# A change to a kernel

A Trainium2 kernel in raw Bass. Each change is traced through the code before it is run; then its result is given, and at the end why.

## The inputs

From the reference program:

~~~python
kernel_name = 'mk_hybrid_d2_jaxref_r8_1127d9'
~~~

The reference program's inputs, by name, type and shape:

~~~text
L0_attn_a_resid_pre: float32 [8, 256, 256]
L0_attn_a_Wq: float32 [2048, 256]
L0_attn_a_Wk: float32 [2048, 256]
L0_attn_a_Wv: float32 [2048, 256]
L0_attn_a_Wo: float32 [256, 2048]
L0_attn_b_attn_norm_w: float32 [256]
L0_attn_b_Wq: float32 [256, 256]
L0_attn_b_Wk: float32 [256, 256]
L0_attn_b_Wv: float32 [256, 256]
L0_attn_b_Wg: float32 [256, 256]
L0_attn_b_Wo: float32 [256, 256]
L0_attn_b_conv_wq: float32 [256, 4]
L0_attn_b_conv_wk: float32 [256, 4]
L0_attn_b_conv_wv: float32 [256, 4]
L0_attn_b_gnorm_w: float32 [32]
L0_attn_b_mlp_norm_w: float32 [256]
L0_attn_b_W_gate: float32 [256, 704]
L0_attn_b_W_down: float32 [352, 256]
L0_ffn_router_w: float32 [16, 256]
L0_ffn_w_gate: float32 [16, 256, 176]
L0_ffn_w_up: float32 [16, 256, 176]
L0_ffn_w_down: float32 [16, 176, 256]
L0_ffn_sh_gate: float32 [256, 704]
L0_ffn_sh_up: float32 [256, 704]
L0_ffn_sh_down: float32 [704, 256]
L0_ffn_sh_gate_w: float32 [256, 1]
L1_attn_a_Wq: float32 [2048, 256]
L1_attn_a_Wk: float32 [2048, 256]
L1_attn_a_Wv: float32 [2048, 256]
L1_attn_a_Wg: float32 [2048, 256]
L1_attn_a_Wo: float32 [256, 2048]
L1_attn_a_Ws1: float32 [16, 256]
L1_attn_a_Ws2: float32 [1024, 16]
L1_attn_a_bs2: float32 [1024]
L1_attn_a_g_norm_weight: float32 [128]
L1_attn_b_norm_w: float32 [256]
L1_attn_b_select_proj_w: float32 [256, 256]
L1_attn_b_select_proj_b: float32 [256]
L1_attn_b_select_gate: float32 [256]
L1_attn_b_x_proj_w: float32 [384, 256]
L1_attn_b_dt_proj_w: float32 [256, 128]
L1_attn_b_dt_proj_b: float32 [256]
L1_attn_b_A_log: float32 [256, 128]
L1_attn_b_D_param: float32 [256]
L1_attn_b_out_proj_w: float32 [256, 256]
L1_ffn_gate_w: float32 [8, 256]
L1_ffn_w1: float32 [8, 176, 256]
L1_ffn_w2: float32 [8, 256, 176]
L1_ffn_w3: float32 [8, 176, 256]
L1_ffn_sw1: float32 [352, 256]
L1_ffn_sw2: float32 [256, 352]
L1_ffn_sw3: float32 [352, 256]
~~~

## The kernel

This version passes the check below. Parts that the changes do not touch are left out, as marked.

~~~python
from contextlib import ExitStack
import numpy as np
import concourse.bass as bass
from concourse import mybir
F32 = mybir.dt.float32
BF16 = mybir.dt.bfloat16
ALU = mybir.AluOpType
ACT = mybir.ActivationFunctionType
AX = mybir.AxisListType.X
P = 128
B, S, D = 8, 256, 256
KC = D // P
TILES = B * S // P
CHUNKS = 4
CT = TILES // CHUNKS
N = CT * P
# ... lines 17 to 25 left out
    def wait(self, carrier=None):
# ... lines 27 to 37 left out
        sb = lambda name, shape, dt=F32: ctx.enter_context(nc.sbuf_tensor(name, shape, dt))
# ... lines 39 to 46 left out
        self.ident = sb("ident", [P, P])
        self.identb = sb("identb", [P, P], BF16)
        self.xn = sb("xn", [P, CT, D])
# ... lines 50 to 62 left out
def dve_stats(nc, sh, dve, c, new, chain, var_ready, rstd_ready):
    for j in range(CT):
        chain.mark(nc.vector.bn_stats(sh.bn[:, j, :], new[:, j, :]))
    chain.wait(carrier=sh.scratch[:, :])
# ... lines 67 to 69 left out
    nc.vector.tensor_scalar(sh.var_eps[:, :], sh.moments[:, :, 1], LN_EPS, None, ALU.add).then_inc(var_ready, 1)
# ... lines 71 to 79 left out
        last = nc.vector.tensor_scalar(sh.xn[:, j, :], sh.x[:, bass.ds(c * CT + j, 1), :],
                                       sh.mean[:, bass.ds(c * CT + j, 1)],
                                       sh.rstd[:, bass.ds(c * CT + j, 1)],
                                       ALU.subtract, ALU.mult)
    last.then_inc(xn_ready, 1)
def pe_features(nc, src, ident, banks, done):
    for kc in range(KC):
        for j in range(CT):
            last = nc.tensor.transpose(banks[kc][:, j * P:(j + 1) * P],
                                       src[:, j, kc * P:(kc + 1) * P], ident[:, :])
        last.then_inc(done, 1)
def dve_add_residual(nc, sh, dve, c, out, out_used, kept):
    dve.wait_ge(kept, c)
    nc.vector.tensor_tensor(sh.fresh[:, :, :], sh.x[:, tiles(c), :], out[:, :, :], ALU.add).then_inc(out_used, 1)
# ... lines 94 to 117 left out
def load_block(nc, sh):
# ... lines 119 to 123 left out
    with nc.Block() as block:
# ... lines 125 to 130 left out
        def _(pool):
            nc.gpsimd.memset(sh.minus_half[:, :], -0.5).then_inc(cleared, 1)
            nc.gpsimd.memset(sh.ident[:, :], 0.0).then_inc(cleared, 1)
# ... lines 134 to 154 left out
def l0_attention_block(nc, sh):
# ... lines 156 to 168 left out
    inv_ready, probs_ready, turned = s("inv_ready"), s("probs_ready"), s("turned")
# ... lines 170 to 172 left out
    with ExitStack() as ctx:
        sb = lambda name, shape, dt=F32: ctx.enter_context(nc.sbuf_tensor(f"a0_{name}", shape, dt))
        ps = lambda name, shape: ctx.enter_context(nc.psum_tensor(f"a0_{name}", shape, F32))
# ... lines 176 to 193 left out
        def _(sp):
            def load_w(h, i):
                sp.dma_start(w[:, i, :, :, :].rearrange("p a k m -> p (a k m)"),
                             d["a0_w"][bass.ds(h, 1), :, 0:3 * D].rearrange("a p m -> (a p) m")).then_inc(w_in[i], 16)
            def load_wo(h, i):
                sp.dma_start(wo[:, i, :],
                             d["a0_w"][bass.ds(h, 1), :, 3 * D:4 * D].rearrange("a p m -> (a p) m")).then_inc(wo_in[i], 16)
            stream(sp, H, [(v_done, load_w), (wo_done, load_wo)])
        @block.tensor
        def _(pe):
# ... lines 204 to 232 left out
            def turn(c, k2, i):
                n = c * H + 2 * k2 + i
                for b in range(SEQS):
# ... lines 236 to 239 left out
                    last.then_inc(turned, 1)
# ... lines 241 to 291 left out
        def _(act):
            act.dma_start(bias[:, :, :], d["a0_bias"]).then_inc(bias_in, 16)
            def take_qkv(c, k2, i):
# ... lines 295 to 297 left out
                nc.scalar.activation(q[:, :], qb[:, :], ACT.Copy, scale=SCALE).then_inc(q_ready, 1)
                act.wait_ge(k_done, n + 1)
                nc.scalar.activation(k[:, :], kb[:, :], ACT.Copy).then_inc(k_ready, 1)
            def take_v(c, k2, i):
                n = c * H + 2 * k2 + i
                act.wait_ge(v_done, n + 1)
                nc.scalar.activation(v[:, i, :, :].rearrange("p j e -> p (j e)"), vb[:, :], ACT.Copy).then_inc(v_ready, 1)
# ... lines 305 to 315 left out
            def take_probsT(c, k2, i):
                act.wait_ge(turned, 2 * (c * H + 2 * k2 + i) + 2)
                nc.scalar.activation(probsT[:, 1, :], score[:, 1, 0:CAUSAL], ACT.Copy).then_inc(probsT_ready[1], 1)
            with act.Fori(0, CHUNKS) as c:
                act.wait_ge(xT_banked, 2 * c + 1)
                nc.scalar.activation(sh.xT[:, 0, :], qb[:, :], ACT.Copy).then_inc(xT_ready, 1)
# ... lines 322 to 336 left out
        def _(pool):
            with pool.Fori(0, CHUNKS) as c:
                with pool.Fori(0, H) as h:
                    n = c * H + h
                    for b in range(SEQS):
                        pool.wait_ge(inv_ready, 2 * n + b + 1)
                        pool.wait_ge(turned, 2 * n)
# ... lines 344 to 352 left out
        def _(dve):
# ... lines 354 to 356 left out
            with dve.Fori(0, CHUNKS) as c:
# ... lines 358 to 361 left out
                with dve.Fori(0, H // 2) as k2:
                    for i in range(2):
# ... lines 364 to 384 left out
                        dve.wait_ge(turned, 2 * n + 1)
# ... lines 386 to 393 left out
def ffn_block(nc, sh, tag, weights, router, sel, experts, top, n_tiles, gated):
    R = experts + 1
# ... lines 396 to 411 left out
    with ExitStack() as ctx:
        sb = lambda name, shape, dt=F32: ctx.enter_context(nc.sbuf_tensor(f"{tag}_{name}", shape, dt))
        ps = lambda name, shape, dt=F32: ctx.enter_context(nc.psum_tensor(f"{tag}_{name}", shape, dt))
# ... lines 415 to 437 left out
        turned = bcast[1][:, 0:N // 2].bitcast(BF16)
        block = ctx.enter_context(nc.Block())
        @block.sync
        def _(sp):
            sp.dma_start(rt[:, :, :], router).then_inc(rt_in, 16)
            def load_gate_up(t, i):
                sp.dma_start(gu[:, i, :, :, :].rearrange("p g k m -> p (g k m)"),
                             weights[bass.ds(t, 1), :, 0:2 * KC * P].rearrange("a p m -> (a p) m")).then_inc(w_gu_in[i], 16)
# ... lines 446 to 514 left out
        def _(act):
# ... lines 516 to 524 left out
            with act.Fori(0, CHUNKS) as c:
                act.wait_ge(xT_banked, 2 * c + 1)
                nc.scalar.activation(sh.xT[:, 0, :], gate[0][:, :], ACT.Copy).then_inc(xT_ready, 1)
                act.wait_ge(shifted, c + 1)
                nc.scalar.activation(exps[:, :, :], logit[:, :, :], ACT.Exp).then_inc(exps_done, 1)
# ... lines 530 to 545 left out
        def _(dve):
# ... lines 547 to 562 left out
            with dve.Fori(0, CHUNKS) as c:
# ... lines 564 to 576 left out
                link(nc.vector.tensor_reduce(total[:, :], exps[:, :, 0:E], AX, ALU.add))
# ... lines 578 to 582 left out
                if gated:
                    link(nc.vector.tensor_reduce(total[:, :], best[:, :, 0:top], AX, ALU.add))
# ... lines 585 to 591 left out
                if gated:
                    link(nc.vector.tensor_tensor(share[:, :, 0:E], share[:, :, 0:E], wide(inv[:, :], E), ALU.mult))
                    link(nc.vector.tensor_scalar(left[:, 0, :, E], exps[:, :, E], 1.0, None, ALU.add))
# ... lines 595 to 601 left out
                nc.vector.tensor_copy(shares[:, :], turned).then_inc(shares_ready, 1)
# ... lines 603 to 611 left out
def retention_block(nc, sh):
    d = sh.dram
    H, DK, TAPS, EPS, MT = 8, 32, 4, 1e-5, 3
    HT = H // KC
# ... lines 616 to 629 left out
    with ExitStack() as ctx:
        sb = lambda name, shape, dt=F32: ctx.enter_context(nc.sbuf_tensor(f"rt_{name}", shape, dt))
        ps = lambda name: ctx.enter_context(nc.psum_tensor(f"rt_{name}", [P, 2, N], F32))
# ... lines 633 to 638 left out
        decay = sb("decay", [P, H, S])
# ... lines 640 to 647 left out
        turned = sb("turned", [P, 2, KC, N])
# ... lines 649 to 656 left out
        A, Bk, C, E = ps("A"), ps("B"), ps("C"), ps("D")
        block = ctx.enter_context(nc.Block())
        flat = lambda t: t.rearrange("p j e -> p (j e)")
        token = lambda bank: bank[:, :, :].rearrange("p a t -> p (a t)").rearrange("p (j e) -> p j e", j=CT)
        @block.sync
        def _(sp):
            for t, name, in_ in ((cols, "rt_cols", 0), (wqkvg, "rt_wqkvg", 1), (swap, "rt_swap", 2),
                                 (rope, "rt_rope", 3), (decay, "rt_decay", 4)):
                sp.dma_start(t[:], d[name]).then_inc(w_in[in_], 16)
        @block.tensor
        def _(pe):
            def turn(src, bank, done):
                pe_features(nc, src, sh.ident, (bank[:, 0, :], bank[:, 1, :]), done)
            for in_ in w_in:
                pe.wait_ge(in_, 16)
            with pe.Fori(0, CHUNKS) as c:
# ... lines 673 to 677 left out
                for a, bank in enumerate((Bk, C, E)):
                    for m in range(KC):
                        for kc in range(KC):
                            last = nc.tensor.matmul(bank[:, m, :], wqkvg[:, a, kc, m * P:(m + 1) * P], sh.xT[:, kc, :],
# ... lines 682 to 688 left out
                for a, bank in enumerate((Bk, C)):
                    pe.wait_ge(silu_ready, 3 * c + a + 1)
                    for m in range(KC):
                        last = nc.tensor.matmul(bank[:, m, :], swap[:, :], qkv[:, a, m, :], start=True, stop=True)
                    last.then_inc(swap_done, 1)
                pe.wait_ge(silu_ready, 3 * c + 3)
                for m in range(KC):
                    for j in range(CT):
                        last = nc.tensor.transpose(token(E)[:, j, m * P:(m + 1) * P],
                                                   qkv[:, 2, m, j * P:(j + 1) * P], sh.ident[:, :])
                last.then_inc(v_turned, 1)
                pe.wait_ge(rot_ready, 2 * c + 2)
                def scores(h):
                    bank, p0, m = (Bk, C)[h % 2], DK * (h % HT), h // HT
                    if h >= 2:
                        pe.wait_ge(a_ready, c * H + h - 1)
                    for b in range(SEQS):
                        for kb in range(2):
                            t0 = b * S
                            last = nc.tensor.matmul(bank[:, b, kb * S:kb * S + S - kb * P],
                                                    turned[p0:p0 + DK, 1, m, t0 + kb * P:t0 + (kb + 1) * P],
                                                    turned[p0:p0 + DK, 0, m, t0 + kb * P:t0 + S],
# ... lines 711 to 741 left out
                for t, bank in enumerate((A, Bk, C)):
                    for a in range(2):
                        for kc in range(KC):
                            last = nc.tensor.matmul(bank[:, a, :], w_gate[:, a, kc, t * P:(t + 1) * P], featT[:, kc, :],
# ... lines 746 to 754 left out
        def _(act):
# ... lines 756 to 764 left out
            with act.Fori(0, CHUNKS) as c:
                act.wait_ge(xn_ready, c + 1)
                squares_of(sh.xn, 0, 3 * c)
                act.wait_ge(xT_banked, 2 * c + 2)
                for kc in range(KC):
                    last = nc.scalar.activation(sh.xT[:, kc, :], A[:, kc, :], ACT.Copy, scale=cols[:, kc, 12:13])
                    if kc == KC - 1:
                        last.then_inc(xT_ready, 2)
                for a, bank in enumerate((Bk, C, E)):
                    act.wait_ge(proj_done, 3 * c + a + 1)
                    act.wait_ge(conv_ready, 3 * c + a)
                    for m in range(KC):
                        last = nc.scalar.activation(raw[:, a, m, :, TAPS - 1:TAPS - 1 + S],
                                                    bank[:, m, :].rearrange("p (b t) -> p b t", b=SEQS), ACT.Copy)
                    last.then_inc(raw_ready, 1)
                act.wait_ge(g_done, c + 1)
                nc.scalar.activation(flat(gate[:, :, :]), A[:, :, :].rearrange("p a t -> p (a t)"), ACT.Silu).then_inc(g_ready, 1)
# ... lines 782 to 786 left out
                nc.scalar.activation(flat(v[:, :, :]), E[:, :, :].rearrange("p a t -> p (a t)"), ACT.Copy).then_inc(v_ready, 1)
                act.wait_ge(o_done, c + 1)
                act.wait_ge(ms_ready, 3 * c + 1)
                nc.scalar.activation(flat(square[:, :, :]), E[:, :, :].rearrange("p a t -> p (a t)"), ACT.Square).then_inc(sq_done, 1)
                act.wait_ge(turned_done, 4 * c + 2)
                nc.scalar.activation(featT[:, :, :].rearrange("p k t -> p (k t)"),
                                     Bk[:, :, :].rearrange("p a t -> p (a t)"), ACT.Copy).then_inc(turned_ready, 1)
# ... lines 794 to 796 left out
                for kc in range(KC):
                    last = nc.scalar.activation(featT[:, kc, :], Bk[:, kc, :], ACT.Copy, scale=cols[:, kc, 13:14])
                last.then_inc(turned_ready, 1)
                for t, bank in enumerate((A, Bk, C)):
                    act.wait_ge(gate_done, c * MT + t + 1)
                    nc.scalar.activation(act_g[:, t, :], bank[:, 0, :], ACT.Silu).then_inc(act_ready, 1)
        @block.gpsimd
        def _(pool):
# ... lines 805 to 809 left out
            with pool.Fori(0, CHUNKS) as c:
                root(3 * c + 1, CT)
                for a in range(2):
                    pool.wait_ge(silu_ready, 3 * c + a + 1)
                    for m in range(KC):
                        for b in range(SEQS):
                            last = nc.gpsimd.tensor_tensor(turned[:, a, m, b * S:(b + 1) * S], qkv[:, a, m, b * S:(b + 1) * S],
# ... lines 817 to 823 left out
        def _(dve):
# ... lines 825 to 827 left out
            def mean_square(chain, n, width, count):
                nc.vector.tensor_scalar(ms[:, 0:width], ms[:, 0:width] if width > CT else squares[:, :], 1.0 / count, EPS,
                                        ALU.mult, ALU.add).then_inc(ms_ready, 1)
# ... lines 831 to 835 left out
            with dve.Fori(0, CHUNKS) as c:
# ... lines 837 to 840 left out
                scale_rows(sh.xn)
                for a in range(3):
                    dve.wait_ge(raw_ready, 3 * c + a + 1)
                    for i in range(TAPS):
                        for m in range(KC):
# ... lines 846 to 849 left out
                            else:
                                ins = nc.vector.scalar_tensor_tensor(out=conv[:, a, m, :, :], in0=shifted, scalar=tap,
                                                                     in1=conv[:, a, m, :, :], op0=ALU.mult, op1=ALU.add)
# ... lines 853 to 857 left out
                for a, bank in enumerate((Bk, C)):
                    dve.wait_ge(swap_done, 2 * c + a + 1)
                    for m in range(KC):
                        ins = nc.vector.tensor_tensor(
                            sines[:, m, :].rearrange("p (b t) -> p b t", b=SEQS),
                            bank[:, m, :].rearrange("p (b t) -> p b t", b=SEQS),
                            rope[:, 1, :].rearrange("p (a t) -> p a t", a=1).broadcast_to([P, SEQS, S]), ALU.mult)
# ... lines 865 to 867 left out
                    nc.vector.tensor_tensor(turned[:, a, :, :].rearrange("p m t -> p (m t)"),
                                            turned[:, a, :, :].rearrange("p m t -> p (m t)"),
                                            sines[:, :, :].rearrange("p m t -> p (m t)"), ALU.add).then_inc(rot_ready, 1)
                    dve.wait_ge(rot_ready, 2 * c + a + 1)
                for h in range(H):
                    dve.wait_ge(a_done, c * H + h + 1)
                    bank = (Bk, C)[h % 2]
                    for b in range(SEQS):
                        nc.vector.tensor_tensor(ad[:, h % 2, b, 0:S], bank[:, b, 0:S], decay[:, h, :], ALU.mult)
                        last = nc.vector.tensor_tensor(ad[:, h % 2, b, S:CAUSAL], bank[:, b, S:CAUSAL],
                                                       decay[:, h, 0:P], ALU.mult)
                    last.then_inc(a_ready, 1)
                dve.wait_ge(g_ready, c + 1)
                chain.mark(nc.vector.tensor_tensor(gate[:, :, :], gate[:, :, :],
                                                   gnw[:, :].rearrange("p (a e) -> p a e", a=1).broadcast_to([P, CT, D]),
                                                   ALU.mult))
                dve.wait_ge(sq_done, 3 * c + 2)
                chain.link(nc.vector.tensor_reduce(ms[:, :], flat(square[:, :, :]).rearrange("p (g e) -> p g e", e=DK),
                                                   AX, ALU.add))
                mean_square(chain, 3 * c + 2, CT * H, DK)
                chain.link(nc.vector.tensor_tensor(
                    flat(og[:, :, :]).rearrange("p (g e) -> p g e", e=DK),
                    E[:, :, :].rearrange("p a t -> p (a t)").rearrange("p (g e) -> p g e", e=DK),
                    rr[:, :].rearrange("p (g a) -> p g a", a=1).broadcast_to([P, CT * H, DK]), ALU.mult))
                nc.vector.tensor_tensor(flat(og[:, :, :]), flat(og[:, :, :]), flat(gate[:, :, :]), ALU.mult).then_inc(og_ready, 1)
                dve.wait_ge(wo_done, c + 1)
                nc.vector.tensor_tensor(hh[:, :, :], sh.xn[:, :, :], token(C), ALU.add).then_inc(h_ready, 1)
# ... lines 895 to 898 left out
                for t, bank in enumerate((A, Bk, C)):
                    dve.wait_ge(act_ready, c * MT + t + 1)
                    nc.vector.tensor_tensor(act_g[:, t, :], act_g[:, t, :], bank[:, 1, :], ALU.mult).then_inc(hidden_ready, 1)
                dve.wait_ge(down_done, c + 1)
                chain.link(nc.vector.tensor_tensor(hh[:, :, :], hh[:, :, :], token(E), ALU.add))
# ... lines 904 to 906 left out
def l1_attention_block(nc, sh):
    d = sh.dram
    H, DH, M, R = 16, 128, 64, 16
# ... lines 910 to 931 left out
    with ExitStack() as ctx:
        sb = lambda name, shape, dt=F32: ctx.enter_context(nc.sbuf_tensor(f"a1_{name}", shape, dt))
        ps = lambda name, shape: ctx.enter_context(nc.psum_tensor(f"a1_{name}", shape, F32))
# ... lines 935 to 966 left out
        pair = ps("pair", [P, 2, N])
        vb, gb = ps("v_bank", [P, N]), ps("g_bank", [P, N])
        ab = ps("a_bank", [P, 2, N])
        out = ps("out", [P, CT, D])
# ... lines 971 to 980 left out
        def _(sp):
            def load_w(h, i):
                sp.dma_start(w[:, i, :], d["a1_w"][bass.ds(h, 1), :, 0:4 * D + M]
                             .rearrange("a p m -> (a p) m")).then_inc(w_in[i], 16)
            def load_wo(h, i):
                sp.dma_start(wo[:, i, :], d["a1_w"][bass.ds(h, 1), :, 4 * D + M:5 * D + M]
# ... lines 987 to 990 left out
        def _(pe):
# ... lines 992 to 1000 left out
            def project_tokens(c, k2, i, a_, bank, done, then=None):
                for j in range(CT):
                    if then and j == CT - 1:
                        pe.wait_ge(*then)
                    for kc in range(KC):
                        last = nc.tensor.matmul(bank[:, j * DH:(j + 1) * DH], sh.xT[:, kc, j * P:(j + 1) * P],
# ... lines 1007 to 1052 left out
            def turn_w(c, k2, i):
                n = c * H + 2 * k2 + i
                for j in range(CT):
                    last = nc.tensor.transpose(wTb[:, j * P:(j + 1) * P], slot_w[:, j, :], sh.ident[:, :])
# ... lines 1057 to 1081 left out
            def turn_o(c, k2, i):
                for j in range(CT):
                    last = nc.tensor.transpose(oTb[:, j * P:(j + 1) * P], og[:, j, :], sh.ident[:, :])
                last.then_inc(oT_done, 1)
            def output(c, k2, i, js, first=False, last_head=False):
                n = c * H + 2 * k2 + i
                if 0 in js:
                    pe.wait_ge(wo_in[i], 16 * (c * HH + k2 + 1))
                    pe.wait_ge(oT_ready, n + 1)
                    if first:
                        pe.wait_ge(out_used, c)
                for j in js:
                    last = nc.tensor.matmul(out[:, j, :], oT[:, i, j * P:(j + 1) * P], wo[:, i, :],
                                            start=first and j % 2 == 0, stop=last_head, skip_group_check=True)
                if CT - 1 in js:
                    last.then_inc(wo_done, 1)
            def head(c, k2, i, following=None, before=None, first=False):
# ... lines 1099 to 1107 left out
                if before:
                    output(c, *before, (0, 1), first=first)
                if following:
# ... lines 1111 to 1113 left out
                    if before:
                        output(c, *before, (2, 3), first=first)
                else:
                    pe.wait_ge(w_ready, n + 1)
                    output(c, *before, (2, 3), first=first)
# ... lines 1119 to 1127 left out
            with pe.Fori(0, CHUNKS) as c:
                pe.wait_ge(xn_ready, c + 1)
                pe.wait_ge(w2_ready, c * H)
                pe_features(nc, sh.xn, sh.ident, (pair[:, 0, :], pair[:, 1, :]), xT_banked)
# ... lines 1132 to 1143 left out
                head(c, 0, 1, following=(1, 0), before=(0, 0), first=True)
# ... lines 1145 to 1150 left out
                nc.tensor.matmul(pair[:, 0, 0:P], sh.ident[:, :], sh.ident[:, :], start=True, stop=True)
# ... lines 1152 to 1154 left out
        def _(act):
            act.dma_start(rope[:, :, :], d["a1_rope"]).then_inc(const_in[1], 16)
            act.dma_start(masks[:, :, :], d["a1_masks"]).then_inc(const_in[2], 16)
            def take_qk(c, k2, i):
                n = c * H + 2 * k2 + i
                act.wait_ge(qk_ready, 2 * n)
                for a_ in range(2):
                    act.wait_ge(qk_cosed, 2 * n + a_ + 1)
                    nc.scalar.activation(swapped[0:64, a_, :], pair[64:P, a_, :], ACT.Copy)
                    nc.scalar.activation(swapped[64:P, a_, :], pair[0:64, a_, :], ACT.Copy).then_inc(qk_swapped, 1)
            def take_v(c, k2, i):
                n = c * H + 2 * k2 + i
                act.wait_ge(v_done, n + 1)
                nc.scalar.activation(v[:, i, :, :].rearrange("p j e -> p (j e)"), vb[:, :], ACT.Copy).then_inc(v_ready, 1)
            def tanh_g(c, k2, i):
# ... lines 1170 to 1172 left out
                nc.scalar.activation(tanh[:, :], gb[:, :], ACT.Tanh, scale=0.5).then_inc(tanh_ready, 1)
            def exp_slots(c, k2, i):
# ... lines 1175 to 1177 left out
                nc.scalar.activation(es[:, :, :], slot_in[:, :, :], ACT.Exp).then_inc(es_ready, 1)
                act.wait_ge(slotT_clipped, n + 1)
                nc.scalar.activation(esT[:, i, :], slotT_in[:, :], ACT.Exp).then_inc(esT_ready, 1)
            def softmax(c, k2, i):
                n = c * H + 2 * k2 + i
                act.wait_ge(shifted, n + 1)
                nc.scalar.activation(exps[:, :, :], ok[:, :, :], ACT.Exp).then_inc(exps_done, 1)
            def take_wT(c, k2, i):
                n = c * H + 2 * k2 + i
                act.wait_ge(wT_done, n + 1)
                nc.scalar.activation(wT[:, :], wTb, ACT.Copy).then_inc(wT_ready, 1)
# ... lines 1189 to 1196 left out
            def take_oT(c, k2, i):
                act.wait_ge(oT_done, c * H + 2 * k2 + i + 1)
                nc.scalar.activation(oT[:, i, :], oTb[:, :], ACT.Copy, scale=gn_half[:, 0:1]).then_inc(oT_ready, 1)
# ... lines 1200 to 1214 left out
            with act.Fori(0, CHUNKS) as c:
                act.wait_ge(xT_banked, 2 * c + 1)
                nc.scalar.activation(sh.xT[:, 0, :], pair[:, 0, :], ACT.Copy).then_inc(xT_ready, 1)
                act.wait_ge(low_done, c + 1)
                nc.scalar.activation(low[0:R, :], vb[0:R, :], ACT.Copy).then_inc(low_ready, 1)
# ... lines 1220 to 1261 left out
        def _(dve):
            def both(v_):
                return v_.rearrange("p (a t) -> p a t", a=1).broadcast_to([P, SEQS, v_.shape[-1]])
            def wide(v_, n_):
                return v_.rearrange("p (j a) -> p j a", a=1).broadcast_to([P, CT, n_])
# ... lines 1267 to 1272 left out
            def sum_qk(c, n):
                for a_ in range(2):
                    dve.wait_ge(qk_cosed, 2 * n + a_ + 1)
                    dve.wait_ge(qk_sined, 2 * n + a_ + 1)
                    nc.vector.tensor_tensor(qk[:, a_, :], cosed[:, a_, :], swapped[:, a_, :], ALU.add).then_inc(qk_ready, 1)
            def take_g(c, n, i):
                dve.wait_ge(tanh_ready, n + 1)
                nc.vector.scalar_tensor_tensor(out=gate[:, i, :, :].rearrange("p j e -> p (j e)"), in0=tanh[:, :], scalar=1.0,
                                               in1=gb[:, :], op0=ALU.add, op1=ALU.mult).then_inc(g_ready, 1)
# ... lines 1282 to 1292 left out
            def masked(c, n, bank, dst, mask, done, ready):
                dve.wait_ge(done, n + 1)
                nc.vector.tensor_tensor(dst[:, :, :], bank[:, :, 0:CAUSAL], both(masks[:, mask, :]), ALU.mult).then_inc(ready, 1)
            HEAD_LINKS = 4
            def slot_softmax(c, n, chain):
# ... lines 1298 to 1304 left out
                chain.link(nc.vector.tensor_reduce(total[:, :], exps[:, :, :], AX, ALU.add))
# ... lines 1306 to 1308 left out
            def mean_square(c, n):
                dve.wait_ge(squares_done, n + 1)
                nc.vector.tensor_scalar(ms[:, :], squares[:, :], 1.0 / DH, EPS, ALU.mult, ALU.add).then_inc(ms_ready, 1)
# ... lines 1312 to 1362 left out
                gate_o(c, c * H + H - 1, 1)
                chain = Chain(dve, own, c * LINKS + H * HEAD_LINKS, STATS_LINKS)
                dve.wait_ge(wo_done, (c + 1) * H)
                dve_add_residual(nc, sh, dve, c, out, out_used, kept)
                dve_stats(nc, sh, dve, c, sh.fresh, chain, var_ready, rstd_ready)
                chain.done()
# ... lines 1369 to 1374 stand in the diff
    a_ready, bias_ready = s("a_ready"), s("bias_ready")
    xn_ready, sq_done, ms_ready, r_ready, normed = s("xn_ready"), s("sq_done"), s("ms_ready"), s("r_ready"), s("normed")
    turned, xT_ready, hsT_ready = s("turned"), s("xT_ready"), s("hsT_ready")
    select_done, mask_ready, xg_ready = s("select_done"), s("mask_ready"), s("xg_ready")
    proj_done, delta_ready, dt_done = s("proj_done"), s("delta_ready"), s("dt_done")
    dt_neg, dt_exp, dt_ln, dt_ready, u_ready = s("dt_neg"), s("dt_exp"), s("dt_ln"), s("dt_ready"), s("u_ready")
    split_ready = s("split_ready")
    packed_in = [s(f"packed_in{i}") for i in range(6)]
    rows_done, c_ready, decay_ready = s("rows_done"), s("c_ready"), s("decay_ready")
    dbu_ready, state_ready, hc_ready, added = s("dbu_ready"), s("state_ready"), s("hc_ready"), s("added")
    y_ready, proj_out, out_used, kept = s("y_ready"), s("proj_out"), s("out_used"), s("kept")
    own, var_ready, rstd_ready = s("own"), s("var"), s("rstd")
    with ExitStack() as ctx:
        sb = lambda name, shape, dt=F32: ctx.enter_context(nc.sbuf_tensor(f"ss_{name}", shape, dt))
        ps = lambda name, banks: ctx.enter_context(nc.psum_tensor(f"ss_{name}", [P, banks, N], F32))
# ... lines 1390 to 1393 left out
        onehot = sb("onehot", [3 * RN, RN, P], BF16)
        cols = sb("cols", [P, KC, 5])
        a_log = sb("a_log", [P, KC, NS])
        a_neg = sb("a_neg", [P, KC, NS])
# ... lines 1398 to 1401 left out
        hsT = sb("hsT", [P, KC, N])
        mask = sb("mask", [P, KC, N])
        xg = sb("xg", [P, KC, N])
        delta = sb("delta", [P, N])
        z, e, w1, low = sb("z", [P, KC, N]), sb("e", [P, KC, N]), sb("w1", [P, KC, N]), sb("low", [P, KC, N])
        dt = sb("dt", [P, KC, N])
        u = sb("u", [P, KC, N])
# ... lines 1409 to 1423 stand in the diff
        def _(sp):
            for n_, (t, name) in enumerate(((cols, "ss_cols"), (a_log, "ss_a_log"), (w_sel, "ss_w_sel"), (w_xp, "ss_w_xp"))):
                sp.dma_start(t[:], d[name]).then_inc(w_in[n_], 16)
            with sp.Fori(0, CHUNKS) as c:
                for bc in range(2):
                    sp.wait_ge(split_ready, 2 * c + bc + 1)
                    for p in range(3):
                        for g in range(G):
                            sp.dma_start(packed[RN * p:RN * (p + 1), bc, g, :],
                                         part[RN * g:RN * (g + 1), bc, p, :]).then_inc(packed_in[3 * bc + p], 16)
        @block.tensor
        def _(pe):
            pe.sem_inc(added, 2)
            for in_ in w_in:
                pe.wait_ge(in_, 16)
            with pe.Fori(0, CHUNKS) as c:
# ... lines 1440 to 1446 stand in the diff
                        last = nc.tensor.matmul(rows[:, 2 + m, :], w_sel[:, kc, m * P:(m + 1) * P], sh.xT[:, kc, :],
                                                start=kc == 0, stop=kc == KC - 1)
# ... lines 1449 to 1455 stand in the diff
                    last.then_inc(proj_done, 1)
                pe.wait_ge(delta_ready, c + 1)
                for m in range(KC):
                    last = nc.tensor.matmul(rows[:, 2 + m, :], w_dt[:, m * P:(m + 1) * P], delta[:, :], start=True, stop=True)
                last.then_inc(dt_done, 1)
# ... lines 1461 to 1463 left out
                def spread(g, k, i, first=False):
                    if not first:
                        pe.wait_ge(c_ready, c * NS + RN * g + 2 * k + i - 1)
                        pe.wait_ge(dbu_ready, c * NS + RN * g + 2 * k + i - 1)
                    for bc in range(2):
                        last = nc.tensor.matmul(rows[:, 2 * bc + i, :], onehot[:, bass.ds(2 * k + i, 1), :],
                                                packed[:, bc, bass.ds(g, 1), :], start=True, stop=True)
                    last.then_inc(rows_done, 1)
                def add(n, i, first=False, final=False):
                    pe.wait_ge(hc_ready, c * NS + n + 3)
                    if first:
                        pe.wait_ge(y_ready, c)
                    for m in range(KC):
                        last = nc.tensor.matmul(y[:, m, :], sh.ident[:, :], hc[:, i, m, :], start=first, stop=final)
                    last.then_inc(added, 1)
# ... lines 1479 to 1496 stand in the diff
                for j in range(CT):
                    for kc in range(KC):
                        last = nc.tensor.matmul(out[:, j, :], yT[:, kc, j * P:(j + 1) * P], w_out[:, kc, :],
                                                start=kc == 0, stop=kc == KC - 1, skip_group_check=True)
                last.then_inc(proj_out, 1)
        @block.scalar
        def _(act):
            for n_, (t, name) in enumerate(((onehot, "ss_onehot"), (w_dt, "ss_w_dt"), (w_out, "ss_w_out"))):
                act.dma_start(t[:], d[name]).then_inc(w_in[4 + n_], 16)
            act.wait_ge(w_in[1], 16)
            nc.scalar.activation(flat(a_neg[:, :, :]), flat(a_log[:, :, :]), ACT.Exp).then_inc(a_ready, 1)
            act.wait_ge(a_ready, 2)
            act.wait_ge(bias_ready, 1)
            with act.Fori(0, CHUNKS) as c:
                act.wait_ge(xn_ready, c + 1)
                act.wait_ge(ms_ready, c)
                for j in range(CT):
                    last = nc.scalar.activation(square[:, j, :], sh.xn[:, j, :], ACT.Square, accum_out=squares[:, j:j + 1])
                last.then_inc(sq_done, 1)
                act.wait_ge(turned, 4 * c + 2)
                for kc in range(KC):
                    last = nc.scalar.activation(sh.xT[:, kc, :], rows[:, kc, :], ACT.Copy, scale=cols[:, kc, 0:1])
                last.then_inc(xT_ready, 1)
                act.wait_ge(select_done, c + 1)
                for m in range(KC):
                    last = nc.scalar.activation(mask[:, m, :], rows[:, 2 + m, :], ACT.Sigmoid, scale=cols[:, m, 2:3],
# ... lines 1523 to 1529 stand in the diff
                nc.scalar.activation(flat(low[:, :, :]), flat(w1[:, :, :]), ACT.Ln).then_inc(dt_ln, 1)
# ... lines 1531 to 1546 stand in the diff
            with pool.Fori(0, CHUNKS) as c:
                pool.wait_ge(ms_ready, c + 1)
                nc.gpsimd.tensor_tensor(rr[:, :], ms[:, :], sh.minus_half[:, 0:CT], ALU.pow).then_inc(r_ready, 1)
                with pool.Fori(0, NS // 2) as k:
                    for i in range(2):
                        n = c * NS + 2 * k + i
                        pool.wait_ge(state_ready, n + 1)
                        pool.wait_ge(c_ready, n + 1)
                        pool.wait_ge(added, n + 1)
                        nc.gpsimd.tensor_tensor(hc[:, i, :, :], state[:, i, :, :],
                                                crow[:, i, :].rearrange("p (a t) -> p a t", a=1).broadcast_to([P, KC, N]),
                                                ALU.mult).then_inc(hc_ready, 1)
# ... lines 1559 to 1561 left out
        def _(dve):
            LINKS = 6 + 2 * 3 + STATS_LINKS
            dve.wait_ge(a_ready, 1)
            nc.vector.tensor_scalar(flat(a_neg[:, :, :]), flat(a_neg[:, :, :]), LEAST, -1.0, ALU.max,
# ... lines 1566 to 1568 left out
            with dve.Fori(0, CHUNKS) as c:
                chain = Chain(dve, own, c * LINKS, LINKS)
                link = chain.link
                dve_normalise(nc, sh, c, xn_ready)
                dve.wait_ge(sq_done, c + 1)
                nc.vector.tensor_scalar(ms[:, :], squares[:, :], 1.0 / D, EPS, ALU.mult, ALU.add).then_inc(ms_ready, 1)
                dve.wait_ge(r_ready, c + 1)
                for j in range(CT):
# ... lines 1577 to 1583 stand in the diff
                    dve.wait_ge(proj_done, 3 * c + 2 + bc)
                    link(nc.vector.tensor_copy(part[:, bc, 0, :], rows[:, bc, :]))
                    link(nc.vector.tensor_tensor(rest[:, bc, :], rows[:, bc, :], part[:, bc, 0, :], ALU.subtract))
                    link(nc.vector.tensor_copy(part[:, bc, 1, :], rest[:, bc, :]))
                    nc.vector.tensor_tensor(part[:, bc, 2, :], rest[:, bc, :], part[:, bc, 1, :],
                                            ALU.subtract).then_inc(split_ready, 1)
                dve.wait_ge(dt_done, c + 1)
                for m in range(KC):
                    chain.mark(nc.vector.tensor_scalar(z[:, m, :], rows[:, 2 + m, :], cols[:, m, 3:4], None, ALU.add))
                chain.wait()
                nc.vector.scalar_tensor_tensor(out=flat(e[:, :, :]), in0=flat(z[:, :, :]), scalar=-1.0,
                                               in1=flat(z[:, :, :]), op0=ALU.mult, op1=ALU.min).then_inc(dt_neg, 1)
                dve.wait_ge(dt_exp, c + 1)
                nc.vector.tensor_scalar(flat(w1[:, :, :]), flat(e[:, :, :]), 1.0, None, ALU.add).then_inc(dt_ln, 1)
                dve.wait_ge(dt_ln, 3 * c + 1)
                link(nc.vector.scalar_tensor_tensor(out=flat(e[:, :, :]), in0=flat(w1[:, :, :]), scalar=-1.0,
                                                    in1=flat(e[:, :, :]), op0=ALU.add, op1=ALU.subtract))
                dve.wait_ge(dt_ln, 3 * c + 3)
                link(nc.vector.tensor_tensor(flat(e[:, :, :]), flat(e[:, :, :]), flat(mask[:, :, :]), ALU.mult))
                link(nc.vector.tensor_tensor(flat(low[:, :, :]), flat(low[:, :, :]), flat(e[:, :, :]), ALU.subtract))
                link(nc.vector.scalar_tensor_tensor(out=flat(dt[:, :, :]), in0=flat(z[:, :, :]), scalar=0.0,
                                                    in1=flat(low[:, :, :]), op0=ALU.max, op1=ALU.add))
# ... lines 1606 to 1624 stand in the diff
                                                          in1=y[:, m, :], op0=ALU.mult, op1=ALU.add)
                last.then_inc(y_ready, 1)
                dve.wait_ge(proj_out, c + 1)
                dve_add_residual(nc, sh, dve, c, out, out_used, kept)
                dve_stats(nc, sh, dve, c, sh.fresh, chain, var_ready, rstd_ready)
                chain.done()
# ... lines 1631 to 1640 left out
def pack_rest(i):
# ... lines 1642 to 1676 left out
    out["ss_onehot"] = np.broadcast_to(hot[:, :, None], (96, 32, P)).astype(mybir.dt.np(BF16))
# ... lines 1678 to 1728 left out
        sh = Shared(nc, ctx, d)
# ... lines 1730 to 1756 left out
~~~

## The check

Each version is built for the chip and then run in the instruction-level simulator with its race detector on. The run must end, and the outputs must be finite and agree with the reference within bounds. A version can fail by a data race, a semaphore race, a deadlock, NaN or inf, wrong values, a read of memory that it has not written, or a refusal by the build. The simulator fills memory that was never written with NaN and refuses most reads of bytes that still belong to an earlier tile. The race detector takes semaphore waits and drains, with what follows from them, as order. Queue order serves between TensorE's matmuls and transposes, except in the row-tile case below; on another engine it does not order a compute instruction's write after an earlier compute instruction's read, whatever the distance. It also counts as data races, when nothing orders them, two engines on one PSUM bank and 32-partition quadrant, reads included; two matmuls from different row tiles of one tiling mode into one bank and quadrant; and two Pool instructions in which different Q7 cores both read or both write the same 16 partitions, the cores being counted from each operand's start partition. A wait on an engine's compute instruction covers its earlier compute instructions. Most reads of SBUF or PSUM bytes last written under another tensor's name are refused, padding included.

## Change 1, to the kernel above

~~~diff
--- before.py
+++ after.py
@@ -1369,6 +1369,7 @@
 def ssm_block(nc, sh):
     d = sh.dram
     NS, G, RN = 128, 4, 32
+    SLOTS = 4
     EPS, FAR, LEAST = 1e-6, 1e25, 1e-22
     s = lambda name: sh.sem(f"ss_{name}")
     w_in = [s(f"w_in{i}") for i in range(7)]
@@ -1409,15 +1410,16 @@
         part = sb("part", [P, 2, 3, N], BF16)
         rest = sb("rest", [P, 2, N])
         packed = sb("packed", [3 * RN, 2, G, N], BF16)
+        dbu = sb("dbu", [P, SLOTS, KC, N])
         decay = sb("decay", [P, 2, KC, N])
         crow = sb("crow", [P, 2, N])
         state = sb("state", [P, 2, KC, N])
         hc = sb("hc", [P, 2, KC, N])
         yT = sb("yT", [P, KC, N])
         rows = ps("rows", 4)
-        dbu = ps("dbu", 2)
+        spare = ps("spare", 2)
         y = ps("y", 2)
-        out = dbu[:, :, :].rearrange("p a t -> p (a t)").rearrange("p (j e) -> p j e", j=CT)
+        out = spare[:, :, :].rearrange("p a t -> p (a t)").rearrange("p (j e) -> p j e", j=CT)
         flat = lambda t: t.rearrange("p k t -> p (k t)")
         block = ctx.enter_context(nc.Block())
         @block.sync
@@ -1440,7 +1442,7 @@
                 pe.wait_ge(normed, c + 1)
                 pe_features(nc, normal, sh.ident, (rows[:, 0, :], rows[:, 1, :]), turned)
                 pe.wait_ge(kept, c)
-                pe_features(nc, sh.xn, sh.ident, (dbu[:, 0, :], dbu[:, 1, :]), turned)
+                pe_features(nc, sh.xn, sh.ident, (spare[:, 0, :], spare[:, 1, :]), turned)
                 pe.wait_ge(xT_ready, c + 1)
                 for m in range(KC):
                     for kc in range(KC):
@@ -1449,7 +1451,7 @@
                 last.then_inc(select_done, 1)
                 pe.wait_ge(xg_ready, c + 1)
                 pe.wait_ge(hsT_ready, c + 1)
-                for m, bank in enumerate((dbu[:, 0, :], rows[:, 0, :], rows[:, 1, :])):
+                for m, bank in enumerate((spare[:, 0, :], rows[:, 0, :], rows[:, 1, :])):
                     for kc in range(KC):
                         last = nc.tensor.matmul(bank, w_xp[:, kc, m * P:(m + 1) * P], xg[:, kc, :],
                                                 start=kc == 0, stop=kc == KC - 1)
@@ -1479,18 +1481,18 @@
                 spread(0, 0, 0, first=True)
                 spread(0, 0, 1, first=True)
                 spread(0, 1, 0)
+                spread(0, 1, 1)
                 add(0, 0, first=True)
-                spread(0, 1, 1)
-                add(1, 1)
                 with pe.Fori(2, RN // 2) as k:
                     for i in range(2):
                         spread(0, k, i)
-                        add(2 * k + i - 2, i)
+                        add(2 * k + i - 3, 1 - i)
                 with pe.Fori(1, G) as g:
                     with pe.Fori(0, RN // 2) as k:
                         for i in range(2):
                             spread(g, k, i)
-                            add(RN * g + 2 * k + i - 2, i)
+                            add(RN * g + 2 * k + i - 3, 1 - i)
+                add(NS - 3, 1)
                 add(NS - 2, 0)
                 add(NS - 1, 1, final=True)
                 pe.wait_ge(y_ready, c + 1)
@@ -1523,7 +1525,7 @@
                                                 bias=gated_bias[:, m:m + 1])
                 last.then_inc(mask_ready, 1)
                 act.wait_ge(proj_done, 3 * c + 1)
-                nc.scalar.activation(delta[:, :], dbu[:, 0, :], ACT.Copy).then_inc(delta_ready, 1)
+                nc.scalar.activation(delta[:, :], spare[:, 0, :], ACT.Copy).then_inc(delta_ready, 1)
                 act.wait_ge(dt_neg, c + 1)
                 nc.scalar.activation(flat(e[:, :, :]), flat(e[:, :, :]), ACT.Exp).then_inc(dt_exp, 1)
                 act.wait_ge(dt_ln, 3 * c + 1)
@@ -1531,16 +1533,22 @@
                 act.wait_ge(dt_ln, 3 * c + 2)
                 nc.scalar.activation(flat(mask[:, :, :]), flat(low[:, :, :]), ACT.Exp, scale=-1.0).then_inc(dt_ln, 1)
                 act.wait_ge(dt_ready, c + 1)
-                with act.Fori(0, NS // 2) as k:
+                def row(k, i, first=False):
+                    n = c * NS + 2 * k + i
+                    if not first:
+                        act.wait_ge(state_ready, n - 1)
+                    for m in range(KC):
+                        last = nc.scalar.activation(decay[:, i, m, :], dt[:, m, :], ACT.Exp,
+                                                    scale=a_neg[:, m, bass.ds(2 * k + i, 1)])
+                    last.then_inc(decay_ready, 1)
+                    act.wait_ge(hc_ready, n + 1)
+                    act.wait_ge(rows_done, n + 1)
+                    nc.scalar.activation(crow[:, i, :], rows[:, 2 + i, :], ACT.Copy).then_inc(c_ready, 1)
+                row(0, 0, first=True)
+                row(0, 1, first=True)
+                with act.Fori(1, NS // 2) as k:
                     for i in range(2):
-                        n = c * NS + 2 * k + i
-                        act.wait_ge(hc_ready, n + 1)
-                        act.wait_ge(rows_done, n + 1)
-                        nc.scalar.activation(crow[:, i, :], rows[:, 2 + i, :], ACT.Copy).then_inc(c_ready, 1)
-                        for m in range(KC):
-                            last = nc.scalar.activation(decay[:, i, m, :], dt[:, m, :], ACT.Exp,
-                                                        scale=a_neg[:, m, bass.ds(2 * k + i, 1)])
-                        last.then_inc(decay_ready, 1)
+                        row(k, i)
         @block.gpsimd
         def _(pool):
             pool.sem_inc(hc_ready, 2)
@@ -1577,7 +1585,7 @@
                     last = nc.vector.tensor_scalar(normal[:, j, :], sh.xn[:, j, :], rr[:, j:j + 1], None, ALU.mult)
                 last.then_inc(normed, 1)
                 dve.wait_ge(turned, 4 * c + 4)
-                nc.vector.tensor_copy(flat(hsT[:, :, :]), flat(dbu[:, :, :])).then_inc(hsT_ready, 1)
+                nc.vector.tensor_copy(flat(hsT[:, :, :]), flat(spare[:, :, :])).then_inc(hsT_ready, 1)
                 dve.wait_ge(mask_ready, c + 1)
                 nc.vector.tensor_tensor(flat(xg[:, :, :]), flat(mask[:, :, :]), flat(sh.xT[:, :, :]), ALU.mult).then_inc(xg_ready, 1)
                 for bc in range(2):
@@ -1606,19 +1614,32 @@
                 nc.vector.tensor_tensor(flat(u[:, :, :]), flat(dt[:, :, :]), flat(xg[:, :, :]), ALU.mult).then_inc(u_ready, 1)
                 dve.wait_ge(u_ready, c + 1)
                 nc.vector.memset(flat(dt[:, :, :]).rearrange("p (a t) -> p a t", t=S)[:, :, 0:1], FAR).then_inc(dt_ready, 1)
-                with dve.Fori(0, NS // 2) as k:
-                    for i in range(2):
-                        n = c * NS + 2 * k + i
-                        dve.wait_ge(rows_done, n + 1)
-                        dve.wait_ge(state_ready, n)
-                        nc.vector.tensor_tensor(dbu[:, :, :], u[:, :, :],
-                                                rows[:, i, :].rearrange("p (a t) -> p a t", a=1).broadcast_to([P, KC, N]),
-                                                ALU.mult).then_inc(dbu_ready, 1)
-                        dve.wait_ge(decay_ready, n + 1)
-                        dve.wait_ge(hc_ready, n + 1)
-                        dve.wait_ge(dbu_ready, n + 1)
-                        nc.vector.tensor_tensor_scan(flat(state[:, i, :, :]), flat(decay[:, i, :, :]), flat(dbu[:, :, :]),
-                                                     0.0, ALU.mult, ALU.add).then_inc(state_ready, 1)
+                def product(m_, j, free=False):
+                    if not free:
+                        dve.wait_ge(state_ready, c * NS + m_ - SLOTS + 1)
+                    dve.wait_ge(rows_done, c * NS + m_ + 1)
+                    nc.vector.tensor_tensor(dbu[:, j, :, :], u[:, :, :],
+                                            rows[:, j % 2, :].rearrange("p (a t) -> p a t", a=1).broadcast_to([P, KC, N]),
+                                            ALU.mult).then_inc(dbu_ready, 1)
+                def scan(m_, j):
+                    n, i = c * NS + m_, j % 2
+                    dve.wait_ge(decay_ready, n + 1)
+                    dve.wait_ge(hc_ready, n + 1)
+                    dve.wait_ge(dbu_ready, n + 1)
+                    nc.vector.tensor_tensor_scan(flat(state[:, i, :, :]), flat(decay[:, i, :, :]), flat(dbu[:, j, :, :]),
+                                                 0.0, ALU.mult, ALU.add).then_inc(state_ready, 1)
+                product(0, 0, free=True)
+                for j in range(SLOTS):
+                    product(j + 1, (j + 1) % SLOTS, free=j + 1 < SLOTS)
+                    scan(j, j)
+                with dve.Fori(1, NS // SLOTS - 1) as k:
+                    for j in range(SLOTS):
+                        product(SLOTS * k + j + 1, (j + 1) % SLOTS)
+                        scan(SLOTS * k + j, j)
+                for j in range(SLOTS):
+                    if j < SLOTS - 1:
+                        product(NS - SLOTS + j + 1, j + 1)
+                    scan(NS - SLOTS + j, j)
                 dve.wait_ge(added, (c + 1) * NS + 2)
                 for m in range(KC):
                     last = nc.vector.scalar_tensor_tensor(out=yT[:, m, :], in0=hsT[:, m, :], scalar=cols[:, m, 4:5],
~~~

### Trace

1. The hunks in diff order:
 - `SLOTS = 4` is a new constant.
 - `dbu` becomes an SBUF tensor [P, 4, KC, N]. The two PSUM banks are renamed `spare`, and `out` is now a view of `spare`.
 - The hs transposes and projection 0 write `spare`.
 - PE order changes: four spreads come first, then add trails spread by 3. An extra `add(NS - 3, 1)` is placed at the end.
 - ACT reads `spare` for `delta`. Its state loop becomes `row`: decay first, gated by `state_ready`, then crow.
 - DVE reads `spare` for `hsT`. Its state loop becomes `product` and `scan`, with product one state ahead over four `dbu` slots.

2. Space. N = 512, KC = 2, so `dbu` costs 4*2*512*4 = 16 KiB per partition. Printed ssm tensors: onehot 8, a_log and a_neg 2, hsT/mask/xg 12, delta 2, z/e/w1/low 16, dt/u 8, part 6, rest 4, packed 8, dbu 16, decay 8, crow 4, state 8, hc 8, yT 4, which is 114 KiB. Left-out ones (normal, square, the w_* weights) have full sizes that are not shown. The shapes implied by their uses add roughly 20 KiB, and the shared x, xn, xT and fresh about 28 KiB. That is far from the ≈208 KiB that the Trainium skill gives under "SBUF size". PSUM stays at 4 + 2 + 2 = 8 banks.

3. The `spare` banks. Writers are the PE transposes after `pe.wait_ge(kept, c)`, projection 0 after `hsT_ready`, and the `out` matmuls after `y_ready`, c + 1. Readers are the `hsT` copy after `turned`, 4c + 4, the `delta` copy after `proj_done`, 3c + 1, and the residual after `proj_out`. PE passes `delta_ready` before it reaches `out`. Every reader uses bytes that PE wrote under `spare`. No other `dbu` reference to PSUM survives in the printed lines.

4. PE indices. Spreads 0, 1, 2, 3, then add 0. At k=2: i=0 gives spread 4 and add(1, 1); i=1 gives spread 5 and add(2, 0). At k=15, i=1: spread 31, add 28. At g=1, k=0, i=0: spread 32, add 29. The last trip is spread 127, add(124, 0). Then come 125 slot 1, 126 slot 0, 127 slot 1. All 128 adds appear once, and the slot is always n % 2. `start` is set only on add 0 and `stop` on add 127; nothing else writes the `y` banks between them.

5. DVE indices. product 0; then product 1, scan 0; product 2, scan 1; product 3, scan 2; product 4 (slot 0, not free), scan 3. `dve.Fori(1, 31)`: k=1, j=0 gives product 5 slot 1, scan 4 slot 0. k=30, j=3 gives product 124 slot 0, scan 123 slot 3. The tail gives products 125, 126, 127 in slots 1, 2, 3 and scans 124 to 127. Since 4 is even, `j % 2` is the state's parity, so `rows[:, j % 2]` matches the spread's `rows[:, i]`, and `state[:, i]` and `decay[:, i]` match too.

6. Can product m overwrite a `dbu` slot still being scanned? DVE queue order does not settle it. For m=4 the wait is `state_ready` >= cNS + 1, meaning scan 0, the slot's last reader, is complete. For m=124 it is cNS + 121, meaning scan 120 is complete. The free products 0 to 3 in chunk c > 0 follow the previous chunk's `dve.wait_ge(added, (c + 1) * NS + 2)`. That count needs add 127, which waited for hc 127, which waited for scan 127. Closed. Reading is closed as well: scan n waits `dbu_ready` >= n + 1, product n, even with product n + 1 already in flight. Both increments come from DVE in order.

7. Decay slots. row n writes `decay[:, i]` after `state_ready` >= n - 1, so n - 1 scans, 0 to n - 2, are done. At n=2 that is one scan (state 0), which read slot 0. At n=127 it is 126 scans, the last being 125, slot 1. Rows 0 and 1 have no such wait, but ACT has passed `dt_ready` >= c + 1. The memset carrying that increment lies on DVE after the previous chunk's `added` wait, so scans 126 and 127 are complete. The scan's read waits `decay_ready` >= n + 1, incremented on the second m.

8. crow, state and hc. crow n waits `hc_ready` >= n + 1. With the initial 2 this means hc 0 to n - 2, so the slot's reader is done. At n = cNS the value is already cNS + 2 once the previous chunk is finished. scan n has the same `hc_ready` wait before overwriting `state[:, i]`. Pool n waits `added` >= n + 1: with the initial 2, add n - 2 is done and its hc slot free. The later adds only delay this.

9. The `rows` banks. spread n overwrites banks i and 2+i after `c_ready` >= n - 1 and `dbu_ready` >= n - 1, so crow n - 2 and product n - 2 have finished reading. product n and crow n wait `rows_done` >= n + 1. DVE touches only banks 0 and 1 here and ACT only 2 and 3. Spreads 0 and 1 depend on left-out lines 1461 to 1463 for the z reads; this change alters neither side of that. No bank is shared at once in what is printed.

10. Does deeper running close a cycle? Suppose all work on states up to m - 1 proceeds.
 - row m's decay needs scan m - 2. That scan sits behind product m - 1 on DVE, which needs spread m - 1, which needs crow m - 3 and product m - 3: earlier.
 - crow m needs hc m - 2. Pool needs scan m - 2, crow m - 2 and add m - 4. PE issues add m - 4 just after spread m - 1 and it needs only hc m - 4.
 - spread m follows add m - 4 and needs crow m - 2 and product m - 2.
 - scan m is behind product m + 1, which needs spread m + 1. That spread is behind add m - 3 (hc m - 3) and needs crow m - 1 and product m - 1. Crow m - 1 needs only hc m - 3.

 Every edge goes to something obtainable without scan m.

11. Chunk start and end for the same question. spread 3 stands before add 0 and needs crow 1 and product 1. Both need only the preceding chunk's hc and spreads 0 and 1; product 1 also stands ahead of scan 0. product 2, ahead of scan 1, needs spread 2, which needs crow 0 and product 0. add 0 needs hc 0 and `y_ready` c. hc 0 and hc 1 need `added` at cNS + 1 and cNS + 2, met by the initial 2. hc 2 needs add 0. At the end, adds 125, 126, 127 wait hc 125, 126, 127. hc 127 needs add 125, which precedes add 126 on PE. It drains.

12. Operands. `product` has one PSUM input (`rows`) and one SBUF input (`u`), within the skill's one-PSUM-input rule under "PSUM". The scan now has two SBUF inputs, `decay` and `dbu`, both starting at partition 0, so the different-quadrant hazard is absent. Port contention with Pool costs only time. `dbu` is fp32 as before, so the values are the same. `flat(dbu[:, j, :, :])` is [P, 1024] like the others.

13. Next-chunk rewrites. DVE rewrites `u` after scan 127's `dbu_ready` wait covered every product. It rewrites `dt` after `decay_ready` covered every Exp. Both are ordered.

14. Weighing. No fault appears. The riskiest new access is product m's write to `dbu[:, j]` over scan m - 4's read, closed by `dve.wait_ge(state_ready, c * NS + m_ - SLOTS + 1)`. Next is the decay write, closed by `act.wait_ge(state_ready, n - 1)`. The slack is exact in both and the dependency walk is acyclic, so the forecast is a pass, with the residual risk in left-out lines.

Verdict before the run: it passes the check (chance of passing: 91 in 100).

### Result

The version passed the check.

## Why change 1 passed

A near version failed with a data race:

~~~text
RaceCondition: Single-core race (core 0)
WRITE(ss_dbu) without proper synchronization with prior op READ(ss_dbu) which is DVE instruction #3994, but this WRITE is only synchronized with DVE instructions through #3992.
Prior Instruction I-5989 : DVE TensorScalarPtr wait:S[ss_dbu_ready]>=R[DVE_tmp_5984] out=[dt.float32@ss_state_set:[[2048, 128], [1, 1024]]] in=[dt.float32@ss_decay_set:[[2048, 128], [1, 1024]], 0, dt.float32@ss_dbu_set:[[2048, 128], [1, 1024]]] op0=AluOpType.mult reverse0=False op1=AluOpType.add reverse1=False apply_transpose=False is_tensor_scalar_addr=False is_scalar_tensor_tensor=True is_tensor_tensor_scan=True negate_second_output=False  update:S[ss_state_ready]++1
[cut]
~~~

From that version to this one:

~~~diff
--- before.py
+++ after.py
@@ -1370,4 +1370,5 @@
     d = sh.dram
     NS, G, RN = 128, 4, 32
+    SLOTS = 4
     EPS, FAR, LEAST = 1e-6, 1e25, 1e-22
     s = lambda name: sh.sem(f"ss_{name}")
@@ -1410,5 +1411,5 @@
         rest = sb("rest", [P, 2, N])
         packed = sb("packed", [3 * RN, 2, G, N], BF16)
-        dbu = sb("dbu", [P, 2, KC, N])
+        dbu = sb("dbu", [P, SLOTS, KC, N])
         decay = sb("decay", [P, 2, KC, N])
         crow = sb("crow", [P, 2, N])
@@ -1614,24 +1615,30 @@
                 dve.wait_ge(u_ready, c + 1)
                 nc.vector.memset(flat(dt[:, :, :]).rearrange("p (a t) -> p a t", t=S)[:, :, 0:1], FAR).then_inc(dt_ready, 1)
-                def product(m_, i):
+                def product(m_, j, free=False):
+                    if not free:
+                        dve.wait_ge(state_ready, c * NS + m_ - SLOTS + 1)
                     dve.wait_ge(rows_done, c * NS + m_ + 1)
-                    nc.vector.tensor_tensor(dbu[:, i, :, :], u[:, :, :],
-                                            rows[:, i, :].rearrange("p (a t) -> p a t", a=1).broadcast_to([P, KC, N]),
+                    nc.vector.tensor_tensor(dbu[:, j, :, :], u[:, :, :],
+                                            rows[:, j % 2, :].rearrange("p (a t) -> p a t", a=1).broadcast_to([P, KC, N]),
                                             ALU.mult).then_inc(dbu_ready, 1)
-                def scan(m_, i):
-                    n = c * NS + m_
+                def scan(m_, j):
+                    n, i = c * NS + m_, j % 2
                     dve.wait_ge(decay_ready, n + 1)
                     dve.wait_ge(hc_ready, n + 1)
                     dve.wait_ge(dbu_ready, n + 1)
-                    nc.vector.tensor_tensor_scan(flat(state[:, i, :, :]), flat(decay[:, i, :, :]), flat(dbu[:, i, :, :]),
+                    nc.vector.tensor_tensor_scan(flat(state[:, i, :, :]), flat(decay[:, i, :, :]), flat(dbu[:, j, :, :]),
                                                  0.0, ALU.mult, ALU.add).then_inc(state_ready, 1)
-                product(0, 0)
-                with dve.Fori(0, NS // 2 - 1) as k:
-                    for i in range(2):
-                        product(2 * k + i + 1, 1 - i)
-                        scan(2 * k + i, i)
-                product(NS - 1, 1)
-                scan(NS - 2, 0)
-                scan(NS - 1, 1)
+                product(0, 0, free=True)
+                for j in range(SLOTS):
+                    product(j + 1, (j + 1) % SLOTS, free=j + 1 < SLOTS)
+                    scan(j, j)
+                with dve.Fori(1, NS // SLOTS - 1) as k:
+                    for j in range(SLOTS):
+                        product(SLOTS * k + j + 1, (j + 1) % SLOTS)
+                        scan(SLOTS * k + j, j)
+                for j in range(SLOTS):
+                    if j < SLOTS - 1:
+                        product(NS - SLOTS + j + 1, j + 1)
+                    scan(NS - SLOTS + j, j)
                 dve.wait_ge(added, (c + 1) * NS + 2)
                 for m in range(KC):
~~~

The easiest place to break was the reuse of a `dbu` slot: a `product` writes over bytes that an earlier `scan` on the same engine may still be reading. The check's rule decides it: outside TensorE, queue order does not order a compute instruction's write after an earlier compute instruction's read.

In this version `dve.wait_ge(state_ready, c * NS + m_ - SLOTS + 1)` stands before the write. For product 4 it asks for 1, so scan 0, the last reader of slot 0, has finished. For product 124 it asks for 121, which is scan 120. The products marked `free=True` are covered by the previous chunk's `dve.wait_ge(added, (c + 1) * NS + 2)`.

The near version had `dbu = sb("dbu", [P, 2, KC, N])` and a `product` that waited only on `rows_done`. There `product(2 * k + i + 1, 1 - i)` rewrites the slot read by the scan just ahead of it in the queue. The message says this: a WRITE of `ss_dbu` against a READ by DVE instruction #3994, a `tensor_tensor_scan`, with order known only through #3992. The exact product is not printed; it is likely the one right behind that scan. With four slots the awaited scan is four states back, so the wait does not hold the next product behind the newest scan.

On a chip. No chip run of this version is shown, and a pass in the simulator leaves that open.

The trace in hindsight. The forecast was right. Step 6 decided it, with the correct counts 1 and 121 and the `added` wait for the free products.

Step 10 is false where it says "Crow m - 1 needs only hc m - 3". It also needs spread m - 1 through `rows_done`, and it queues behind its own decay, whose `act.wait_ge(state_ready, n - 1)` at n = m - 1 needs scans 0 to m - 3. All are earlier than scan m, so no cycle arises.

Step 2 estimated left-out weights, and step 9 left the z reads to left-out lines. Step 3's reuse of `spare` across chunks needs no left-out line: `pe.wait_ge(normed, c + 1)` waits on a DVE instruction behind the previous chunk's residual, which is the last reader of `out`. The pass settles these doubts for the check.

To carry over. When a DVE product is issued ahead of a scan over rotating SBUF slots, compute for each write which scan last read that slot, and find a wait whose count covers that scan, including the first uses in each chunk.
